# Adaptive-layernorm block with scanned linear attention and top-two expert routing

A Trainium2 kernel in raw Bass, and a series of changes to it. Each change is traced through the code, then its result is given.

The kernel runs five instruction queues that are ordered only by semaphores and by waits on counts. `part_a` takes 32 sequences through layer norm, attention and routing, and scatters each token's rows into per-expert lists in DRAM. `part_b` computes the shared expert, and `part_c` takes 36 groups of four 128-row tiles through the routed experts and scatters the results. `pipeline` writes the first steps and the tail out with integer counts and runs the middle as a hardware loop; each stage works at a fixed lag, so item n in one engine's stage meets item n in another's, in most cases through a count of n + 1. Buffers such as `xt`, `xtT`, `hid`, `hidT` and `h2` have two slots, picked by parity, and a writer waits until the reader two items back has finished.

## The inputs

The reference program's inputs, by name, type and shape:

~~~text
L0_attn_x: float32 [32, 256, 128]
L0_attn_W_qkv: float32 [128, 384]
L0_attn_b_qkv: float32 [384]
L0_attn_W_out: float32 [128, 128]
L0_attn_b_out: float32 [128]
L0_ffn_router_w: float32 [128, 16]
L0_ffn_expert_bias: float32 [16]
L0_ffn_shared_w1: float32 [1, 128, 512]
L0_ffn_shared_w2: float32 [1, 128, 512]
L0_ffn_shared_w3: float32 [1, 512, 128]
L0_ffn_routed_w1: float32 [16, 128, 128]
L0_ffn_routed_w2: float32 [16, 128, 128]
L0_ffn_routed_w3: float32 [16, 128, 128]
L0_c: float32 [32, 128]
L0_wmod: float32 [128, 768]
~~~

## The kernel

This version passes the check below. Parts that the changes do not touch are left out, as marked.

~~~python
from contextlib import ExitStack
import concourse.bass as bass
from concourse import mybir
F32 = mybir.dt.float32
BF16 = mybir.dt.bfloat16
U32 = mybir.dt.uint32
I32 = mybir.dt.int32
ALU = mybir.AluOpType
ACT = mybir.ActivationFunctionType
AX_X = mybir.AxisListType.X
P = 128
D = 128
NSEQ, L = 32, 256
TPS = L // P
NTILE = NSEQ * TPS
NTOK = NSEQ * L
H, E = 16, 8
NE, RH, TOPK = 16, 128, 2
SH = 512
SM = SH // P
EPS_FEAT, EPS_DEN, EPS_LN = 1e-4, 1e-6, 1e-5
QSCALE = float(E) ** -0.5
BSEQ = 2
BT = BSEQ * TPS
UNROLL = 2 * BSEQ
ROW = D + 4
C_ID, C_E1, C_G1, C_G2 = D, D + 1, D + 2, D + 3
CAP = NTOK + P
SURPLUS = NE * CAP
RT = NTOK * TOPK // P + NE
GT = 4
UNROLL_C = 4
NG = RT // GT
YROWS = NTOK * TOPK + 2 * NE * P
FC = 4
def adaln_block(nc, x, w_qkv, b_qkv, w_out, b_out, router_w, expert_bias,
                sw1, sw2, sw3, rw1, rw2, rw3, c, wmod, out):
    with ExitStack() as ctx:
        def sb(name, shape, dt=F32):
            return ctx.enter_context(nc.sbuf_tensor(name, shape, dt))
        def sem(name):
            return ctx.enter_context(nc.semaphore(name))
        lists = nc.dram_tensor("lists", [SURPLUS + NE * P, ROW], F32, kind="Internal").ap()
        routed = nc.dram_tensor("routed", [YROWS, D], F32, kind="Internal").ap()
# ... lines 45 to 54 left out
        sw3_sb = sb("sw3_sb", [P, SM, D])
        rw1_sb = sb("rw1_sb", [D, NE * RH])
        rw2_sb = sb("rw2_sb", [D, NE * RH])
        rw3_sb = sb("rw3_sb", [RH, NE * D])
        ident = sb("ident", [P, P])
        pick_f = sb("pick_f", [P, E, P])
# ... lines 61 to 63 left out
        ones = sb("ones", [P, L])
        eio = sb("eio", [P, NE])
        expert_base = sb("expert_base", [P, NE])
        tok_id = sb("tok_id", [P, NTILE])
# ... lines 68 to 71 left out
        c_silu = sb("c_silu", [NSEQ, D])
        cT = sb("cT", [D, NSEQ])
        mod = sb("mod", [D, 6, NSEQ])
        mod_abs = sb("mod_abs", [D, NSEQ])
        mod_sign = sb("mod_sign", [D, NSEQ])
        ga_bout = sb("ga_bout", [D, NSEQ])
        bcol = sb("bcol", [P, 4])
        q_bias = sb("q_bias", [P, 1])
        q_bias1 = sb("q_bias1", [P, 1])
        k_bias1 = sb("k_bias1", [P, 1])
        pool_note = sb("pool_note", [1, 1])
        carrier_dve = sb("carrier_dve", [1, 1])
        carrier_pool = sb("carrier_pool", [1, 1])
        stats = sb("stats", [P, 2, TPS, 6])
        mv1 = sb("mv1", [P, TPS, 2])
        var1 = sb("var1", [P, TPS])
        rstd1 = sb("rstd1", [P, TPS])
        pairs_a = sb("pairs_a", [P, 6, 2, L])
        xn1 = pairs_a[:, 0, :, :].rearrange("p b (a d) -> p b a d", a=TPS)
        xn2 = pairs_a[:, 1, :, :].rearrange("p b (a d) -> p b a d", a=TPS)
        hT = pairs_a[:, 2, :, :]
        singles_a = sb("singles_a", [P, 10, L])
        ex = singles_a[:, 0:2, :]
        feat = singles_a[:, 2:4, :]
        qk = pairs_a[:, 3, :, :]
# ... lines 97 to 148 left out
        W = FC * P
# ... lines 150 to 154 left out
        hidT = a_z[:, 6 * W:8 * W].rearrange("p (b t) -> p b t", b=2)
        xt = a_pairs[:, 0:2 * GT * ROW].rearrange("p (b j r) -> p b j r", b=2, r=ROW)
        yrow = a_pairs[:, 2 * GT * ROW:2 * GT * (ROW + D)].rearrange("p (b j d) -> p b j d", b=2, d=D)
        gb_abs, gb_sign = (a_z[:, k * W:(k + 1) * W].rearrange("p (k d) -> p k d", d=D) for k in range(2))
        sh_mul = sb("sh_mul", [P, FC, D])
        first = sb("first", [P, GT])
        gdiff = sb("gdiff", [P, GT])
        gsel = sb("gsel", [P, GT])
        gate = sb("gate", [P, UNROLL_C, GT])
        dest = sb("dest", [P, UNROLL_C, GT], U32)
        y0, y1, osum = (w[:, 0:2 * W].rearrange("p (b a d) -> p b a d", b=2, d=D)
                        for w in (rw1_sb, rw2_sb, rw3_sb))
        ps = ctx.enter_context(nc.psum_tensor("ps", [P, 8, 512], F32))
        p_hT = ps[:, 0, 0:L]
# ... lines 169 to 179 left out
        p_place = ps[:, 7, 320:320 + BT * NE].rearrange("p (a e) -> p a e", a=BT)
        p_total = ps[:, 7, 448:448 + NE]
        names = """w_attn w_mod w_shared w_routed bias_in c_in fill_ok ident_ok pick_ok sel_ok tri_ok
            consts_ok fill_zero fill_cols vconst_ok c_exp_ok c_chain c_silu_ok cT_ps cT_ok mod_ps mod_raw mod_ok
            mod_chain gb_ps gb_ok gb_chain bq_ok wout_zero surplus_out carry0_ok
            stats1 aggr1 veps1 rstd1_ok xn1_ok hT_ps hT_ok qk_ps v_ps exp_ok v_ok exmin_ok feat_ok qk_ok lnk_ok
            rk0_ok rkt_ok rk_ok ratio_ok rep_ps scan_ok z_ok den_ps deneps_ok rden_ok rdT_ps rdT_ok num_ps norm_ok
            att_ps attT_ok attb_ps x1_ok stats2 aggr2 veps2 rstd2_ok xn2_ok h2T_ps h2_ok log_ps
            rowh_ok rexp_ok sc1_ok sc_ok selb_ok top_ok topi_ok topf_ok onehot_ok chosen_ok gtmp_ok rowmeta_ok
            place_ps place_ok ptmp_ok pos_ok carry_ok
            tb cnt_ok tiles_ok fills_out sh_ps sh_act sh_gate sh_out_ps sh_half sh_mul
            xtT_ps xtT_ok hidT_ps hidT_ok hid_ps hid_act hid_ok y_ps y_ok first_ok gdiff_ok gsel_ok gate_ok dest_ok
            osum0 osum1 osum_ok carrier_a carrier_c""".split()
        s = {n: sem(n) for n in names}
        x_in = [sem(f"x_in{i}") for i in range(2)]
        copied = [sem(f"h2_copied{i}") for i in range(2)]
        scat = [sem(f"scattered{i}") for i in range(2)]
        xt_in = [sem(f"xt_in{i}") for i in range(2)]
        yout = [sem(f"y_scattered{i}") for i in range(2)]
        y_in = [sem(f"y_in{i}") for i in range(2)]
        o_out = [sem(f"out_written{i}") for i in range(2)]
        def need(eng, name, n):
            if not isinstance(n, int) or n > 0:
                eng.wait_ge(s[name] if isinstance(name, str) else name, n)
        def need_apart(eng, name, n):
            need(eng, name, n)
            if not isinstance(n, int):
                nc.vector.memset(carrier_dve[:, :], 0.0)
        def need_apart_pool(eng, name, n, written, times):
            need(eng, written, times)
            need(eng, name, n)
            nc.gpsimd.tensor_tensor(carrier_pool[:, :], eio[0:1, 0:1], eio[0:1, 0:1],
                                    ALU.add).then_inc(s[written], 1)
        LA, LB, LC, LD, LE, LR1, LR2 = 0, 1, 2, 3, 4, 5, 6
        LH, LO = 0, 1
        LT, LHID, LG, LY = 0, 1, 2, 3
        LX, LCOPY = 0, 7
        def pipeline(eng, step, count, unroll, lags, head):
            def written_out(t):
                step(t // unroll, t % unroll, lambda lag: 0 <= t - lag < count)
            for t in range(head):
                written_out(t)
            with eng.Fori(head // unroll, count // unroll, 1) as i:
                for u in range(unroll):
                    step(i, u, lambda lag: True)
            for t in range(count, count + lags):
                written_out(t)
        def part_a(eng, step, lags=LR2, head=2 * UNROLL):
            pipeline(eng, step, NSEQ, UNROLL, lags, head)
        def part_b(eng, step):
            pipeline(eng, step, NTILE // FC, 2, LO, 4)
        def part_c(eng, step):
            pipeline(eng, step, NG, UNROLL_C, LY, 2 * UNROLL_C)
        def seq(i, u, lag):
            return i * UNROLL + (u - lag)
        def item(i, u, lag):
            return i * 2 + (u - lag)
        def group(i, u, lag):
            return i * UNROLL_C + (u - lag)
        def turns(i, u, lag, every):
            return i * (UNROLL // every) + (u - lag) // every
        def ends_batch(u, lag):
            return (u - lag) % BSEQ == BSEQ - 1
        def rset(u, lag):
            return ((u - lag) % UNROLL) // BSEQ
        def batches(i, u, lag):
            return turns(i, u, lag, BSEQ) + 1
        def spread(ap, axis, n):
            shape = list(ap.shape)
            return ap.unsqueeze(axis).broadcast_to(shape[:axis] + [n] + shape[axis:])
        block = ctx.enter_context(nc.Block())
        @block.sync
        def _(sp):
# ... lines 253 to 269 left out
            sp.dma_start(lists[SURPLUS:SURPLUS + NE * P, :].rearrange("(p e) r -> p e r", p=P),
                         fill[:, :, :]).then_inc(s["surplus_out"], 16)
            def step(i, u, on):
                if on(LX) and not (isinstance(i, int) and i == 0 and u < 2):
                    n = turns(i, u, LX, 2)
                    need(sp, x_in[u % 2], n * 16)
                    sp.dma_start(resid[:, bass.ds(seq(i, u, LX) * TPS, TPS), :],
                                 x[bass.ds(seq(i, u, LX), 1)].rearrange("o (a p) d -> p (o a) d", p=P)
                                 ).then_inc(x_in[u % 2], 16)
                if on(LCOPY):
                    q, b = seq(i, u, LCOPY), (u - LCOPY) % 2
                    need(sp, "h2_ok", q + 1)
                    need(sp, copied[b], turns(i, u, LCOPY, 2) * 16)
                    sp.dma_start(h2T[:, bass.ds(q * L, L)], h2[:, b, :]).then_inc(copied[b], 16)
            part_a(sp, step, LCOPY, 3 * UNROLL)
            sp.dma_start(sw1_sb[:, :], sw1[0]).then_inc(s["w_shared"], 16)
            sp.dma_start(sw2_sb[:, :], sw2[0]).then_inc(s["w_shared"], 16)
            sp.dma_start(sw3_sb[:, :, :], sw3[0].rearrange("(m p) d -> p m d", p=P)).then_inc(s["w_shared"], 16)
            sp.dma_start(rw1_sb[:, :].rearrange("p (e r) -> p e r", e=NE),
                         rw1.rearrange("e d r -> d e r")).then_inc(s["w_routed"], 16)
            sp.dma_start(rw2_sb[:, :].rearrange("p (e r) -> p e r", e=NE),
                         rw2.rearrange("e d r -> d e r")).then_inc(s["w_routed"], 16)
            sp.dma_start(rw3_sb[:, :].rearrange("p (e d) -> p e d", e=NE),
                         rw3.rearrange("e r d -> r e d")).then_inc(s["w_routed"], 16)
            sp.wait_ge(s["fill_ok"], 2)
            sp.wait_ge(s["cnt_ok"], 1)
            with sp.Fori(0, NE, 1) as e:
                n = sp.value_load(cnt_i[0:1, bass.ds(e, 1)], min_val=0, max_val=NTOK)
                sp.dma_start(lists[bass.ds(n + e * CAP, P), :].rearrange("(p a) r -> p a r", a=1),
                             fill[:, bass.ds(e, 1), :]).then_inc(s["fills_out"], 16)
            sp.wait_ge(s["fills_out"], 16 * NE)
            sp.wait_ge(s["tiles_ok"], 1)
            for r in range(2):
                sp.wait_ge(scat[r], 16 * TOPK * BT * (NSEQ // BSEQ // 2))
            def load_group(g, par):
                for j in range(GT):
                    r0 = sp.value_load(row0_i[0:1, bass.ds(g * GT + j, 1)], min_val=0,
                                       max_val=SURPLUS + (NE - 1) * P)
                    sp.dma_start(xt[:, par, j:j + 1, :],
                                 lists[bass.ds(r0, P), :].rearrange("(p a) r -> p a r", a=1)
                                 ).then_inc(xt_in[par], 16)
            for par in range(2):
                load_group(par, par)
            with sp.Fori(1, NG // 2, 1) as i:
                for par in range(2):
                    need(sp, "gate_ok", i * 2 + par - 1)
                    need(sp, "dest_ok", i * 2 + par - 1)
                    need(sp, "xtT_ps", i * 2 + par - 1)
                    load_group(i * 2 + par, par)
            for r in range(2):
                sp.wait_ge(yout[r], 16 * GT * (NG // 2))
            def load_y(n, par):
                sp.dma_start(y0[:, par, :, :], routed[bass.ds(n * (FC * P), FC * P), :].rearrange(
                    "(a p) d -> p a d", p=P)).then_inc(y_in[par], 16)
                sp.dma_start(y1[:, par, :, :], routed[bass.ds(n * (FC * P) + NTOK, FC * P), :].rearrange(
                    "(a p) d -> p a d", p=P)).then_inc(y_in[par], 16)
            def store_out(n, par):
                sp.dma_start(out[bass.ds(n * 2, 2)].rearrange("b (a p) d -> p (b a) d", p=P),
                             osum[:, par, :, :]).then_inc(o_out[par], 16)
# ... lines 329 to 342 left out
        def _(gp):
# ... lines 344 to 352 left out
            g.iota(eio[:, :], [[1, NE]], base=0, channel_multiplier=0,
                   allow_small_or_imprecise_dtypes=True).then_inc(s["consts_ok"], 1)
            g.iota(expert_base[:, :], [[CAP, NE]], base=0, channel_multiplier=0,
                   allow_small_or_imprecise_dtypes=True).then_inc(s["consts_ok"], 1)
            g.iota(tok_id[:, :], [[P, NTILE]], base=NTOK, channel_multiplier=1,
                   allow_small_or_imprecise_dtypes=True).then_inc(s["consts_ok"], 1)
            g.iota(jio[:, :], [[1, RT]], base=0, channel_multiplier=0,
                   allow_small_or_imprecise_dtypes=True).then_inc(s["consts_ok"], 1)
            gp.wait_ge(s["ident_ok"], 1)
            g.affine_select(out=ident[:, :], in_=ident[:, :], compare_op=ALU.not_equal, fill=1.0, base=0,
                            pattern=[[-1, P]], channel_multiplier=1).then_inc(s["ident_ok"], 1)
            gp.wait_ge(s["pick_ok"], 1)
            g.affine_select(out=pick_f[:, :, :].rearrange("p f (h e) -> p f h e", e=E),
                            in_=pick_f[:, :, :].rearrange("p f (h e) -> p f h e", e=E),
                            compare_op=ALU.not_equal, fill=1.0, base=0,
                            pattern=[[-1, E], [-E, H], [0, E]], channel_multiplier=1).then_inc(s["pick_ok"], 1)
            gp.wait_ge(s["sel_ok"], 1)
            g.affine_select(out=head_sel[:, :], in_=head_sel[:, :], compare_op=ALU.is_ge, fill=0.0, base=0,
                            pattern=[[-E, 32]], channel_multiplier=1).then_inc(s["sel_ok"], 1)
            gp.wait_ge(s["sel_ok"], 2)
            g.affine_select(out=head_sel[:, :], in_=head_sel[:, :], compare_op=ALU.is_ge, fill=0.0, base=E - 1,
                            pattern=[[E, 32]], channel_multiplier=-1).then_inc(s["sel_ok"], 1)
            gp.wait_ge(s["tri_ok"], 1)
            g.affine_select(out=tri[:, :], in_=tri[:, :], compare_op=ALU.is_gt, fill=0.0, base=0,
                            pattern=[[1, P]], channel_multiplier=-1).then_inc(s["tri_ok"], 1)
            g.memset(fill[:, :, :], 0.0).then_inc(s["fill_zero"], 1)
            gp.wait_ge(s["fill_zero"], 1)
            g.memset(fill[:, :, C_E1:C_E1 + 1], -1.0).then_inc(s["fill_cols"], 1)
            g.iota(fill[:, :, C_ID:C_ID + 1].rearrange("p e a -> p (e a)"), [[P, NE]], base=NTOK * TOPK + NE * P,
                   channel_multiplier=1, allow_small_or_imprecise_dtypes=True).then_inc(s["fill_cols"], 1)
            gp.wait_ge(s["fill_cols"], 2)
            g.memset(pool_note[:, :], 0.0).then_inc(s["fill_ok"], 1)
            gp.wait_ge(s["surplus_out"], 16)
            g.iota(fill[:, :, C_ID:C_ID + 1].rearrange("p e a -> p (e a)"), [[P, NE]], base=NTOK * TOPK,
                   channel_multiplier=1, allow_small_or_imprecise_dtypes=True).then_inc(s["fill_ok"], 1)
            def step(i, u, on):
                if on(LA):
                    need(gp, "veps1", seq(i, u, LA) + 1)
                    g.tensor_tensor(rstd1[:, :], var1[:, :], minus_half[:, :], ALU.pow).then_inc(s["rstd1_ok"], 1)
                if on(LC):
                    q, b = seq(i, u, LC), (u - LC) % 2
                    need(gp, "qk_ok", q + 1)
                    need(gp, "num_ps", q - 1)
                    need(gp, "den_ps", q - 1)
                    for n, f in enumerate([E] + list(range(E))):
                        need(gp, "scan_ok", q * (E + 1) + n + 1)
                        g.tensor_tensor(z[:, b, f, :], state[:, b, f, :], qk[:, b, :],
                                        ALU.mult).then_inc(s["z_ok"], 1)
                if on(LD):
                    need(gp, "veps2", seq(i, u, LD) + 1)
                    g.tensor_tensor(rstd2[:, :], var2[:, :], minus_half[:, :], ALU.pow).then_inc(s["rstd2_ok"], 1)
                if on(LR2) and ends_batch(u, LR2):
                    r, n = rset(u, LR2), batches(i, u, LR2)
                    need(gp, "rowh_ok", n * BSEQ)
                    need(gp, "rowmeta_ok", n * 3)
                    need_apart_pool(gp, "pos_ok", n, "carrier_a", n - 1)
                    for j in range(BT):
                        for k in range(TOPK):
                            gp.indirect_dma_start(lists, bass.IndirectOffsetOnAxis(pos[:, r, k, j:j + 1], 0),
                                                  rows[:, r, j, :], None).then_inc(scat[r], 16)
            gp.wait_ge(s["consts_ok"], 7)
            part_a(gp, step)
            def put(i, u, on):
                if on(LY):
                    n, par = group(i, u, LY), (u - LY) % 2
                    need(gp, "y_ok", n + 1)
                    need_apart_pool(gp, "dest_ok", n + 1, "carrier_c", n)
                    for j in range(GT):
                        gp.indirect_dma_start(routed, bass.IndirectOffsetOnAxis(dest[:, (u - LY) % UNROLL_C, j:j + 1], 0),
                                              yrow[:, par, j, :], None).then_inc(yout[par], 16)
            gp.wait_ge(s["carrier_a"], NSEQ // BSEQ)
            part_c(gp, put)
        @block.scalar
        def _(act):
            a = nc.scalar
            act.wait_ge(s["c_in"], 16)
            a.activation(c_exp[:, :], c_sb[:, :], ACT.Exp, scale=-1.0).then_inc(s["c_exp_ok"], 1)
            def step(i, u, on):
                if on(LD):
                    q = seq(i, u, LD)
                    need(act, "rdT_ps", q + 1)
                    need(act, "norm_ok", q)
                    a.activation(rdenT[:, :], p_rdT, ACT.Copy).then_inc(s["rdT_ok"], 1)
                if on(LB):
                    q, b = seq(i, u, LB), (u - LB) % 2
                    need(act, "hT_ps", q + 1)
                    need(act, "mod_ok", 1)
                    need(act, "v_ps", q - 1)
                    a.activation(hT[:, b, :], p_hT, ACT.Identity, scale=mod[:, 1, bass.ds(q, 1)],
                                 bias=mod[:, 0, bass.ds(q, 1)]).then_inc(s["hT_ok"], 1)
                if on(LE):
                    q = seq(i, u, LE)
                    b = (u - LE) % 2
                    need(act, "h2T_ps", q + 1)
                    need(act, "log_ps", q - 1)
                    need(act, copied[b], turns(i, u, LE, 2) * 16)
                    a.activation(h2[:, b, :], p_h2T, ACT.Identity, scale=mod[:, 4, bass.ds(q, 1)],
                                 bias=mod[:, 3, bass.ds(q, 1)]).then_inc(s["h2_ok"], 1)
                if on(LD):
                    q = seq(i, u, LD)
                    need(act, "att_ps", q + 1)
                    need(act, "attb_ps", q)
                    a.activation(attT[:, :], p_att, ACT.Identity, scale=mod[:, 2, bass.ds(q, 1)],
                                 bias=ga_bout[:, bass.ds(q, 1)]).then_inc(s["attT_ok"], 1)
                if on(LB):
                    q, b = seq(i, u, LB), (u - LB) % 2
                    need(act, "qk_ps", q + 1)
                    need(act, "bq_ok", 3)
                    need(act, "feat_ok", q * 2)
                    a.activation(ex[:, 0, :], p_qk[:, 0, :], ACT.Exp, bias=q_bias[:, :]).then_inc(s["exp_ok"], 1)
                    a.activation(ex[:, 1, :], p_qk[:, 1, :], ACT.Exp, bias=bcol[:, 1:2]).then_inc(s["exp_ok"], 1)
                    need(act, "v_ps", q + 1)
                    need(act, "rep_ps", (q - 1) * 4)
                    a.activation(vT[:, b, :], p_v, ACT.Identity, bias=bcol[:, 2:3]).then_inc(s["v_ok"], 1)
                if on(LE):
                    q, r = seq(i, u, LE), rset(u, LE)
                    j = TPS * ((u - LE) % BSEQ)
                    need(act, "log_ps", q + 1)
                    need(act, scat[r], turns(i, u, LE, UNROLL) * (16 * TOPK * BT))
                    a.activation(rows[:, r, j:j + TPS, 0:D], p_back, ACT.Copy).then_inc(s["rowh_ok"], 1)
                    need(act, "sc1_ok", turns(i, u, LE, BSEQ) - 1)
                    a.activation(rexp[:, r, j:j + TPS, :], p_log, ACT.Exp, scale=-1.0).then_inc(s["rexp_ok"], 1)
                if on(LB):
                    q = seq(i, u, LB)
                    need(act, "feat_ok", q * 2 + 2)
                    a.activation(lnk[:, :], feat[:, 1, :], ACT.Ln).then_inc(s["lnk_ok"], 1)
                    need(act, "lnk_ok", q + 1)
                    need(act, "rk_ok", q)
                    a.activation(rk0[:, :], lnk[:, :], ACT.Exp, scale=-1.0).then_inc(s["rk0_ok"], 1)
            part_a(act, step)
            def shared(i, u, on):
                if on(LH):
                    for m in range(SM):
                        n = item(i, u, LH) * SM + m
                        need(act, "sh_ps", n + 1)
                        need(act, "sh_gate", n - 1)
                        a.activation(act_s[:, m % 2, :], ps[:, m % 2, :], ACT.Silu).then_inc(s["sh_act"], 1)
            part_b(act, shared)
            def experts(i, u, on):
                if on(LT):
                    n, par = group(i, u, LT), u % 2
                    need(act, "xtT_ps", n + 1)
                    need(act, "hid_ps", n - 1)
                    a.activation(xtT[:, par, :], ps[:, 0, :], ACT.Copy).then_inc(s["xtT_ok"], 1)
                if on(LG):
                    n, par = group(i, u, LG), (u - LG) % 2
                    need(act, "hidT_ps", n + 1)
                    need(act, "y_ps", n - 1)
                    a.activation(hidT[:, par, :], ps[:, 1, :], ACT.Copy).then_inc(s["hidT_ok"], 1)
                if on(LHID):
                    n, par = group(i, u, LHID), (u - LHID) % 2
                    need(act, "hid_ps", n + 1)
                    need(act, "hidT_ps", n - 1)
                    a.activation(hid[:, par, :], ps[:, 2 + 2 * par, :], ACT.Silu).then_inc(s["hid_act"], 1)
            part_c(act, experts)
        @block.tensor
        def _(pe):
            mm = nc.tensor.matmul
            pe.wait_ge(s["ident_ok"], 2)
            pe.wait_ge(s["c_silu_ok"], 1)
            nc.tensor.transpose(ps[:, 0, 0:NSEQ], c_silu[:, :], ident[0:NSEQ, 0:NSEQ]).then_inc(s["cT_ps"], 1)
            pe.wait_ge(s["cT_ok"], 1)
            pe.wait_ge(s["w_mod"], 16)
            for k in range(6):
                m = mm(ps[:, 1, k * NSEQ:(k + 1) * NSEQ], wmod_sb[:, k * D:(k + 1) * D], cT[:, :],
                       start=True, stop=True)
            m.then_inc(s["mod_ps"], 1)
            for n in range(NSEQ // 4):
                need(pe, "gb_ok", n - 1)
                for k in range(4):
                    q = 4 * n + k
                    m = mm(ps[:, 2 + n % 2, k * D:(k + 1) * D], cT[:, q:q + 1].broadcast_to([D, P]),
                           wmod_sb[:, 5 * D:6 * D], start=True, stop=True)
                m.then_inc(s["gb_ps"], 1)
            pe.wait_ge(s["gb_ok"], NSEQ // 4)
# ... lines 528 to 532 left out
            def pair(q, b, n):
                need(pe, "v_ok", q + 1)
                need(pe, "scan_ok", q * (E + 1) + (2 * n - 1) if n >= 2 else (q - 1) * (E + 1) + (2 * n + 7))
                for j in range(2):
                    m = mm(p_rep[:, n % 2, j * L:(j + 1) * L], pick_f[:, 2 * n + j, :], vT[:, b, :],
                           start=True, stop=True)
                m.then_inc(s["rep_ps"], 1)
            def step(i, u, on):
                if on(LC):
                    pair(seq(i, u, LC), (u - LC) % 2, 0)
# ... lines 543 to 578 left out
                if on(LB):
# ... lines 580 to 587 left out
                    m.then_inc(s["qk_ps"], 1)
                    mm(p_v, wqkv_sb[:, 2 * D:3 * D], hT[:, b, :], start=True, stop=True).then_inc(s["v_ps"], 1)
                if on(LC):
                    pair(seq(i, u, LC), (u - LC) % 2, 3)
# ... lines 592 to 624 left out
                if on(LC):
# ... lines 626 to 640 left out
                    m.then_inc(s["num_ps"], 1)
            part_a(pe, step)
            pe.wait_ge(s["w_shared"], 48)
            for b in range(2):
# ... lines 645 to 649 left out
            def shared(i, u, on):
                if on(LH):
                    c0 = item(i, u, LH)
                    for m_ in range(SM):
                        n = c0 * SM + m_
                        need(pe, "sh_act", n - 1)
                        need(pe, "sh_gate", n - 1)
                        for w, bank in ((sw1_sb, 0), (sw2_sb, 2)):
                            m = mm(ps[:, bank + m_ % 2, :], w[:, m_ * P:(m_ + 1) * P],
                                   h2T[:, bass.ds(c0 * (FC * P), FC * P)], start=True, stop=True)
                        m.then_inc(s["sh_ps"], 1)
                if on(LO):
                    n, par = item(i, u, LO), (u - LO) % 2
                    need(pe, "sh_gate", n * SM + SM)
                    need(pe, "sh_mul", n - 1)
                    for j in range(FC):
                        for m_ in range(SM):
                            m = mm(ps[:, 4 + par, j * D:(j + 1) * D], gate_s[:, par, m_, j * P:(j + 1) * P],
                                   sw3_sb[:, m_, :], start=(m_ == 0), stop=(m_ == SM - 1))
                    m.then_inc(s["sh_out_ps"], 1)
            part_b(pe, shared)
            pe.wait_ge(s["w_routed"], 48)
            pe.wait_ge(s["tiles_ok"], 1)
            pe.wait_ge(s["sh_act"], NTILE // FC * SM)
            pe.wait_ge(s["sh_gate"], NTILE // FC * SM)
            pe.wait_ge(s["sh_mul"], NTILE // FC)
            def experts(i, u, on):
                if on(LT):
                    n, par = group(i, u, LT), u % 2
                    need(pe, xt_in[par], (i * (UNROLL_C // 2) + u // 2 + 1) * (16 * GT))
                    need(pe, "xtT_ok", n)
                    for j in range(GT):
                        m = nc.tensor.transpose(ps[:, 0, j * P:(j + 1) * P], xt[:, par, j, 0:D], ident[:, :])
                    m.then_inc(s["xtT_ps"], 1)
                if on(LG):
                    n, par = group(i, u, LG), (u - LG) % 2
                    need(pe, "hid_ok", n + 1)
                    need(pe, "hidT_ok", n)
                    for j in range(GT):
                        m = nc.tensor.transpose(ps[:, 1, j * P:(j + 1) * P], hid[:, par, j * P:(j + 1) * P],
                                                ident[:, :])
                    m.then_inc(s["hidT_ps"], 1)
                if on(LHID):
                    n, par = group(i, u, LHID), (u - LHID) % 2
                    experts_of = [pe.value_load(et_i[0:1, bass.ds(n * GT + j, 1)], min_val=0, max_val=NE - 1)
                                  for j in range(GT)]
                    need(pe, "xtT_ok", n + 1)
                    need(pe, "hid_act", n - 1)
                    need(pe, "hid_ok", n - 1)
                    for j in range(GT):
                        for w, bank in ((rw1_sb, 2), (rw2_sb, 3)):
                            m = mm(ps[:, bank + 2 * par, j * P:(j + 1) * P], xtT[:, par, j * P:(j + 1) * P],
                                   w[:, bass.ds(experts_of[j] * RH, RH)], start=True, stop=True)
                    m.then_inc(s["hid_ps"], 1)
                if on(LY):
                    n, par = group(i, u, LY), (u - LY) % 2
                    experts_of = [pe.value_load(et_i[0:1, bass.ds(n * GT + j, 1)], min_val=0, max_val=NE - 1)
                                  for j in range(GT)]
                    need(pe, "hidT_ok", n + 1)
                    need(pe, "y_ok", n - 1)
                    for j in range(GT):
                        m = mm(ps[:, 6 + par, j * D:(j + 1) * D], hidT[:, par, j * P:(j + 1) * P],
                               rw3_sb[:, bass.ds(experts_of[j] * D, D)], start=True, stop=True)
                    m.then_inc(s["y_ps"], 1)
            part_c(pe, experts)
        @block.vector
        def _(ve):
            v = nc.vector
            tt, ts, stt = v.tensor_tensor, v.tensor_scalar, v.scalar_tensor_tensor
            ve.wait_ge(s["c_exp_ok"], 1)
            ts(c_exp[:, :], c_exp[:, :], 1.0, None, ALU.add).then_inc(s["c_chain"], 1)
            ve.wait_ge(s["c_chain"], 1)
            v.reciprocal(c_exp[:, :], c_exp[:, :]).then_inc(s["c_chain"], 1)
            ve.wait_ge(s["c_chain"], 2)
            tt(c_silu[:, :], c_sb[:, :], c_exp[:, :], ALU.mult).then_inc(s["c_silu_ok"], 1)
# ... lines 725 to 743 left out
            def gate_of(dst, src, mag, sign, n, name):
                ts(mag, src, -1.0, None, ALU.mult).then_inc(s[name], 1)
                ts(sign, src, 0.0, 2.0, ALU.is_ge, ALU.mult).then_inc(s[name], 1)
                ve.wait_ge(s[name], n + 2)
                tt(mag, mag, src, ALU.max).then_inc(s[name], 1)
                ts(sign, sign, -1.0, None, ALU.add).then_inc(s[name], 1)
                ve.wait_ge(s[name], n + 4)
                ts(mag, mag, 0.25, None, ALU.max).then_inc(s[name], 1)
                ve.wait_ge(s[name], n + 5)
                return tt(dst, mag, sign, ALU.mult)
# ... lines 754 to 767 left out
            def norm_stats(q, which, src, mv, var, names):
                st, ag, ep = names
                for j in range(TPS):
                    v.bn_stats(stats[:, which, j, :], src(j)).then_inc(s[st], 1)
                need_apart(ve, st, q * TPS + TPS)
                for j in range(TPS):
                    v.bn_aggr(mv[:, j, :], stats[:, which, j, :]).then_inc(s[ag], 1)
                need(ve, ag, q * TPS + TPS)
                ts(var[:, :], mv[:, :, 1:2].rearrange("p a b -> p (a b)"), EPS_LN, None, ALU.add).then_inc(s[ep], 1)
            def scan(q, b, f, data):
                v.tensor_tensor_scan(state[:, b, f, :], ratio[:, b, :], data, 0.0,
                                     ALU.mult, ALU.add).then_inc(s["scan_ok"], 1)
            def pair(q, b, n):
                need(ve, "rep_ps", q * 4 + n + 1)
                for j in range(2):
                    scan(q, b, 2 * n + j, p_rep[:, n % 2, j * L:(j + 1) * L])
            def step(i, u, on):
                if on(LC):
                    q, b = seq(i, u, LC), (u - LC) % 2
# ... lines 787 to 870 left out
            def q_c(i, u):
                return seq(i, u, LC)
# ... lines 873 to 902 left out
            def places(i, u):
                r, n = rset(u, LR2), batches(i, u, LR2)
                need(ve, "place_ps", n)
                need(ve, "carry_ok", n - 1)
                tt(place[:, :, :], p_place, spread(carry[:, :], 1, BT), ALU.add).then_inc(s["place_ok"], 1)
                need(ve, "place_ok", n)
                tt(ptmp[:, :, :, :], onehot[:, :, :, :], spread(place[:, :, :], 1, TOPK),
                   ALU.mult).then_inc(s["ptmp_ok"], 1)
                tt(carry[:, :], carry[:, :], p_total, ALU.add).then_inc(s["carry_ok"], 1)
                need(ve, "ptmp_ok", n)
                with nc.allow_low_precision(reason="whole numbers below 2^24, one term not zero"):
                    v.tensor_reduce(pos[:, r, :, :], ptmp[:, :, :, :], AX_X, ALU.add).then_inc(s["pos_ok"], 1)
            part_a(ve, step)
            links = [0]
            def link(ins):
                links[0] += 1
                ins.then_inc(s["tb"], 1)
                ve.wait_ge(s["tb"], links[0])
            ve.wait_ge(s["carry_ok"], NSEQ // BSEQ)
            link(tt(cnt[:, :], carry[:, :], expert_base[:, :], ALU.subtract))
            v.tensor_copy(cnt_i[:, :], cnt[:, :]).then_inc(s["cnt_ok"], 1)
# ... lines 924 to 966 left out
            def experts(i, u, on):
                if on(LHID):
                    n, par = group(i, u, LHID), (u - LHID) % 2
                    need(ve, "hid_act", n + 1)
                    need(ve, "hid_ps", n + 1)
                    tt(hid[:, par, :], hid[:, par, :], ps[:, 3 + 2 * par, :], ALU.mult).then_inc(s["hid_ok"], 1)
                    quad = (u - LHID) % UNROLL_C
                    e1, id2, g1, g2 = (xt[:, par, :, k:k + 1].rearrange("p j a -> p (j a)")
                                       for k in (C_E1, C_ID, C_G1, C_G2))
                    half = i * (UNROLL_C // 2) + (u - LHID) // 2
                    need(ve, xt_in[par], (half + 1) * (16 * GT))
                    need(ve, "gate_ok", n)
                    need(ve, "dest_ok", n)
                    tt(first[:, :], e1, et[:, bass.ds(n * GT, GT)], ALU.is_equal).then_inc(s["first_ok"], 1)
                    tt(gdiff[:, :], g1, g2, ALU.subtract).then_inc(s["gdiff_ok"], 1)
                    need(ve, "first_ok", n + 1)
                    need(ve, "gdiff_ok", n + 1)
                    tt(gsel[:, :], first[:, :], gdiff[:, :], ALU.mult).then_inc(s["gsel_ok"], 1)
                    need(ve, yout[par], (half - 1) * (16 * GT))
                    stt(out=dest[:, quad, :], in0=first[:, :], scalar=-float(NTOK), in1=id2,
                        op0=ALU.mult, op1=ALU.add).then_inc(s["dest_ok"], 1)
                    need(ve, "gsel_ok", n + 1)
                    need(ve, "y_ok", n - 3)
                    tt(gate[:, quad, :], gsel[:, :], g2, ALU.add).then_inc(s["gate_ok"], 1)
                if on(LY):
                    n, par = group(i, u, LY), (u - LY) % 2
                    need(ve, "y_ps", n + 1)
                    need(ve, yout[par], (i * (UNROLL_C // 2) + (u - LY) // 2) * (16 * GT))
                    tt(yrow[:, par, :, :], ps[:, 6 + par, :].rearrange("p (j d) -> p j d", d=D),
                       gate[:, (u - LY) % UNROLL_C, :].unsqueeze(2).broadcast_to([P, GT, D]), ALU.mult).then_inc(s["y_ok"], 1)
            ve.wait_ge(s["sh_mul"], NTILE // FC)
            part_c(ve, experts)
            def total(n, i, par):
                need(ve, y_in[par], i * 32 + 32)
                need(ve, o_out[par], i * 16)
                tt(osum[:, par, :, :], y0[:, par, :, :], y1[:, par, :, :], ALU.add).then_inc(s["osum0"], 1)
                need(ve, "osum0", n + 1)
                for k in range(2):
                    gb = gb_rows[:, bass.ds(n * 2 + k, 1), :].broadcast_to([P, TPS, D])
                    tt(osum[:, par, k * TPS:(k + 1) * TPS, :], osum[:, par, k * TPS:(k + 1) * TPS, :], gb,
                       ALU.mult).then_inc(s["osum1"], 1)
                need(ve, "osum1", n * 2 + 2)
                tt(osum[:, par, :, :], osum[:, par, :, :], resid[:, bass.ds(n * FC, FC), :],
                   ALU.add).then_inc(s["osum_ok"], 1)
            for par in range(2):
                total(par, 0, par)
# ... lines 1013 to 1015 left out
_INS = ["L0_attn_x", "L0_attn_W_qkv", "L0_attn_b_qkv", "L0_attn_W_out", "L0_attn_b_out", "L0_ffn_router_w",
        "L0_ffn_expert_bias", "L0_ffn_shared_w1", "L0_ffn_shared_w2", "L0_ffn_shared_w3", "L0_ffn_routed_w1",
        "L0_ffn_routed_w2", "L0_ffn_routed_w3", "L0_c", "L0_wmod"]
def kernel(**inputs):
# ... lines 1020 to 1024 left out
    for name in _INS:
        a = np.ascontiguousarray(inputs[name])
        arrays[f"in_{name}"] = a
        args.append(nc.dram_tensor(f"in_{name}", a.shape, mybir.dt.from_np(a.dtype), kind="ExternalInput").ap())
    args.append(nc.dram_tensor("out_x", (NSEQ, L, D), F32, kind="ExternalOutput").ap())
# ... lines 1030 to 1033 left out
~~~

## The check

Each version is built for the chip and then run in the instruction-level simulator with its race detector on. The run must end, and the outputs must be finite and agree with the reference within bounds. A version can fail by a data race (a PSUM bank conflict among them), a semaphore race, a deadlock, NaN or inf, wrong values, a read of memory that it has not written, or a refusal by the build. The simulator fills memory that was never written with NaN and refuses most reads of bytes that still belong to an earlier tile.

## Change 1, to the kernel above

~~~diff
--- before.py
+++ after.py
@@ -224,8 +224,8 @@
                     step(i, u, lambda lag: True)
             for t in range(count, count + lags):
                 written_out(t)
-        def part_a(eng, step, lags=LR2, head=2 * UNROLL):
-            pipeline(eng, step, NSEQ, UNROLL, lags, head)
+        def part_a(eng, step, lags=LR2):
+            pipeline(eng, step, NSEQ, UNROLL, lags, 2 * UNROLL)
         def part_b(eng, step):
             pipeline(eng, step, NTILE // FC, 2, LO, 4)
         def part_c(eng, step):
@@ -281,7 +281,7 @@
                     need(sp, "h2_ok", q + 1)
                     need(sp, copied[b], turns(i, u, LCOPY, 2) * 16)
                     sp.dma_start(h2T[:, bass.ds(q * L, L)], h2[:, b, :]).then_inc(copied[b], 16)
-            part_a(sp, step, LCOPY, 3 * UNROLL)
+            part_a(sp, step, LCOPY)
             sp.dma_start(sw1_sb[:, :], sw1[0]).then_inc(s["w_shared"], 16)
             sp.dma_start(sw2_sb[:, :], sw2[0]).then_inc(s["w_shared"], 16)
             sp.dma_start(sw3_sb[:, :, :], sw3[0].rearrange("(m p) d -> p m d", p=P)).then_inc(s["w_shared"], 16)
@@ -490,17 +490,17 @@
             part_b(act, shared)
             def experts(i, u, on):
                 if on(LT):
-                    n, par = group(i, u, LT), u % 2
+                    n, par = item(i, u, LT), u % 2
                     need(act, "xtT_ps", n + 1)
                     need(act, "hid_ps", n - 1)
                     a.activation(xtT[:, par, :], ps[:, 0, :], ACT.Copy).then_inc(s["xtT_ok"], 1)
                 if on(LG):
-                    n, par = group(i, u, LG), (u - LG) % 2
+                    n, par = item(i, u, LG), (u - LG) % 2
                     need(act, "hidT_ps", n + 1)
                     need(act, "y_ps", n - 1)
                     a.activation(hidT[:, par, :], ps[:, 1, :], ACT.Copy).then_inc(s["hidT_ok"], 1)
                 if on(LHID):
-                    n, par = group(i, u, LHID), (u - LHID) % 2
+                    n, par = item(i, u, LHID), (u - LHID) % 2
                     need(act, "hid_ps", n + 1)
                     need(act, "hidT_ps", n - 1)
                     a.activation(hid[:, par, :], ps[:, 2 + 2 * par, :], ACT.Silu).then_inc(s["hid_act"], 1)
~~~

`part_a` loses its `head` argument, so the sync queue writes out `2 * UNROLL` steps, and the scalar queue's three `experts` stages compute `n` with `item` instead of `group`. Two things are to be checked: whether the sync queue's `copied` waits are valid from the loop's first pass, and whether the `xtT_ps`, `hidT_ps` and `hid_ps` waits cover the group that each activation reads.

With a head of 8, `on(LCOPY)` holds in the sync queue's head only at t = 7. The loop starts at `i` = 2, where the sequence index is 1 to 4 for `u` = 0 to 3, and `turns(i, u, LCOPY, 2) * 16` gives 0, 16, 16 and 32: sixteen per earlier copy from the same slot. The `copied` waits hold.

In the scalar queue `item` advances 2 per pass of four groups. It equals `group` while `i` = 0. At `i` = 1, `u` = 0, `LG` handles group 2 with `n` = 0: it waits for `hidT_ps` 1 in place of 3, and `need(act, "y_ps", n - 1)` gets -1 and emits nothing. It then writes `hidT[:, 0, :]`, a part of `a_z`, which PE's `LY` of group 0 reads. The furthest PE point the scalar queue has awaited is `hid_ps` 3, and PE issues that `LHID` ahead of `LY` of group 0.

`LT` of that step is short too, `xtT_ps` 3 for 5, but its read of bank 0 collides only with PE's group-4 transposes, which stand behind `LY` of group 0. The `hidT` overwrite is unordered against its reader.

Verdict: it fails with a data race.

Result: the version failed with a data race.

~~~text
RaceCondition: Single-core race (core 0)
WRITE(z) without proper synchronization with prior op READ(z) which is PE instruction #2008, but this WRITE is only synchronized with PE instructions through #2007.
Prior Instruction I-3973 :  PE Matmult out=[dt.float32@ps_set+3072:[[4096, 128], [1, 128]]] in=[dt.float32@rw3_sb_set:R[PE_tmp_3971][[2048, 128], [1, 128]], dt.float32@z_set+3072:[[4608, 128], [1, 128]]] start_tensor_calc=True stop_tensor_calc=True tile_size=(128, 128) tile_position=(0, 0) 
Current Instruction I-2168 : ACT Activation wait:S[hidT_ps]>=1 out=[dt.float32@z_set+3072:[[4608, 128], [1, 512]]] in=[dt.float32@ps_set+512:[[4096, 128], [1, 512]], 0, 1, 0] func=ActivationFunctionType.Copy  update:S[hidT_ok]++1
~~~

## Change 2, to the kernel above

~~~diff
--- before.py
+++ after.py
@@ -490,12 +490,12 @@
             part_b(act, shared)
             def experts(i, u, on):
                 if on(LT):
-                    n, par = group(i, u, LT), u % 2
+                    n, par = item(i, u, LT), u % 2
                     need(act, "xtT_ps", n + 1)
                     need(act, "hid_ps", n - 1)
                     a.activation(xtT[:, par, :], ps[:, 0, :], ACT.Copy).then_inc(s["xtT_ok"], 1)
                 if on(LG):
-                    n, par = group(i, u, LG), (u - LG) % 2
+                    n, par = item(i, u, LG), (u - LG) % 2
                     need(act, "hidT_ps", n + 1)
                     need(act, "y_ps", n - 1)
                     a.activation(hidT[:, par, :], ps[:, 1, :], ACT.Copy).then_inc(s["hidT_ok"], 1)
~~~

In the scalar queue's `experts`, the `LT` and `LG` stages compute `n` with `item` instead of `group`, while `LHID` keeps `group`. Two things are to be checked: whether the `xtT_ps` wait in `LT` covers the transposes whose result is read from `ps[:, 0, :]`, and whether the `hidT_ps` wait in `LG` covers those whose result is read from `ps[:, 1, :]`.

PE raises `xtT_ps` once per group, so group 4's transposes are done at 5. At `i` = 1, `u` = 0 the scalar queue's `LT` handles group 4 with `item` = 2 and waits for `xtT_ps` 3; the step before it had already passed 4. The copy from `ps[:, 0, :]` is ordered behind group 3's transposes but not behind group 4's, so this wait does not cover its group. The access it conflicts with, PE's write of bank 0 for group 4, stands in PE's queue behind `LY` of group 0.

The next stage of the same step is `LG`, for group 2, with `item` = 0. It waits for `hidT_ps` 1 where group 2 needs 3, and `need(act, "y_ps", n - 1)` receives -1, so no wait is emitted; with `n` = 2 the count is 1. The activation writes `hidT[:, 0, :]`, inside `a_z`, the slot that PE's `LY` matmuls of group 0 read. The furthest PE point awaited so far is `hid_ps` 3, from `LHID` of group 2, and PE's step places `LY` of group 0 after it. Nothing orders that read before the overwrite.

Verdict: it fails with a data race.

Result: the version failed with a data race.

~~~text
RaceCondition: Single-core race (core 0)
WRITE(z) without proper synchronization with prior op READ(z) which is PE instruction #2008, but this WRITE is only synchronized with PE instructions through #2007.
Prior Instruction I-4005 :  PE Matmult out=[dt.float32@ps_set+3072:[[4096, 128], [1, 128]]] in=[dt.float32@rw3_sb_set:R[PE_tmp_4003][[2048, 128], [1, 128]], dt.float32@z_set+3072:[[4608, 128], [1, 128]]] start_tensor_calc=True stop_tensor_calc=True tile_size=(128, 128) tile_position=(0, 0) 
Current Instruction I-2187 : ACT Activation wait:S[hidT_ps]>=1 out=[dt.float32@z_set+3072:[[4608, 128], [1, 512]]] in=[dt.float32@ps_set+512:[[4096, 128], [1, 512]], 0, 1, 0] func=ActivationFunctionType.Copy  update:S[hidT_ok]++1
~~~

## Change 3, to the kernel above

~~~diff
--- before.py
+++ after.py
@@ -81,7 +81,6 @@
         k_bias1 = sb("k_bias1", [P, 1])
         pool_note = sb("pool_note", [1, 1])
         carrier_dve = sb("carrier_dve", [1, 1])
-        carrier_pool = sb("carrier_pool", [1, 1])
         stats = sb("stats", [P, 2, TPS, 6])
         mv1 = sb("mv1", [P, TPS, 2])
         var1 = sb("var1", [P, TPS])
@@ -189,7 +188,7 @@
             place_ps place_ok ptmp_ok pos_ok carry_ok
             tb cnt_ok tiles_ok fills_out sh_ps sh_act sh_gate sh_out_ps sh_half sh_mul
             xtT_ps xtT_ok hidT_ps hidT_ok hid_ps hid_act hid_ok y_ps y_ok first_ok gdiff_ok gsel_ok gate_ok dest_ok
-            osum0 osum1 osum_ok carrier_a carrier_c""".split()
+            osum0 osum1 osum_ok""".split()
         s = {n: sem(n) for n in names}
         x_in = [sem(f"x_in{i}") for i in range(2)]
         copied = [sem(f"h2_copied{i}") for i in range(2)]
@@ -204,12 +203,10 @@
         def need_apart(eng, name, n):
             need(eng, name, n)
             if not isinstance(n, int):
-                nc.vector.memset(carrier_dve[:, :], 0.0)
-        def need_apart_pool(eng, name, n, written, times):
-            need(eng, written, times)
-            need(eng, name, n)
-            nc.gpsimd.tensor_tensor(carrier_pool[:, :], eio[0:1, 0:1], eio[0:1, 0:1],
-                                    ALU.add).then_inc(s[written], 1)
+                if eng.engine == nc.vector.engine:
+                    nc.vector.memset(carrier_dve[:, :], 0.0)
+                else:
+                    nc.gpsimd.tensor_tensor(pool_note[:, :], eio[0:1, 0:1], eio[0:1, 0:1], ALU.add)
         LA, LB, LC, LD, LE, LR1, LR2 = 0, 1, 2, 3, 4, 5, 6
         LH, LO = 0, 1
         LT, LHID, LG, LY = 0, 1, 2, 3
@@ -224,8 +221,8 @@
                     step(i, u, lambda lag: True)
             for t in range(count, count + lags):
                 written_out(t)
-        def part_a(eng, step, lags=LR2, head=2 * UNROLL):
-            pipeline(eng, step, NSEQ, UNROLL, lags, head)
+        def part_a(eng, step, lags=LR2):
+            pipeline(eng, step, NSEQ, UNROLL, lags, 2 * UNROLL)
         def part_b(eng, step):
             pipeline(eng, step, NTILE // FC, 2, LO, 4)
         def part_c(eng, step):
@@ -281,7 +278,7 @@
                     need(sp, "h2_ok", q + 1)
                     need(sp, copied[b], turns(i, u, LCOPY, 2) * 16)
                     sp.dma_start(h2T[:, bass.ds(q * L, L)], h2[:, b, :]).then_inc(copied[b], 16)
-            part_a(sp, step, LCOPY, 3 * UNROLL)
+            part_a(sp, step, LCOPY)
             sp.dma_start(sw1_sb[:, :], sw1[0]).then_inc(s["w_shared"], 16)
             sp.dma_start(sw2_sb[:, :], sw2[0]).then_inc(s["w_shared"], 16)
             sp.dma_start(sw3_sb[:, :, :], sw3[0].rearrange("(m p) d -> p m d", p=P)).then_inc(s["w_shared"], 16)
@@ -405,7 +402,7 @@
                     r, n = rset(u, LR2), batches(i, u, LR2)
                     need(gp, "rowh_ok", n * BSEQ)
                     need(gp, "rowmeta_ok", n * 3)
-                    need_apart_pool(gp, "pos_ok", n, "carrier_a", n - 1)
+                    need_apart(gp, "pos_ok", n)
                     for j in range(BT):
                         for k in range(TOPK):
                             gp.indirect_dma_start(lists, bass.IndirectOffsetOnAxis(pos[:, r, k, j:j + 1], 0),
@@ -416,11 +413,10 @@
                 if on(LY):
                     n, par = group(i, u, LY), (u - LY) % 2
                     need(gp, "y_ok", n + 1)
-                    need_apart_pool(gp, "dest_ok", n + 1, "carrier_c", n)
+                    need_apart(gp, "dest_ok", n + 1)
                     for j in range(GT):
                         gp.indirect_dma_start(routed, bass.IndirectOffsetOnAxis(dest[:, (u - LY) % UNROLL_C, j:j + 1], 0),
                                               yrow[:, par, j, :], None).then_inc(yout[par], 16)
-            gp.wait_ge(s["carrier_a"], NSEQ // BSEQ)
             part_c(gp, put)
         @block.scalar
         def _(act):
~~~

`need_apart_pool`, `carrier_pool` and their semaphores are removed; `need_apart` serves both engines, writing `pool_note` on GpSimd only for non-integer counts, and the sync queue's `part_a` head becomes `2 * UNROLL`. Two things are to be checked: whether successive writes of `pool_note` are ordered as the race detector requires, and whether each indirect DMA reads `pos` or `dest` only after the awaited count is reached.

In `need_apart` the GpSimd branch writes `pool_note` and carries no `.then_inc`. It is emitted only for non-integer counts, so in `part_c` it starts with the loop at `i` = 2: `u` = 0 writes for group 5, `u` = 1 for group 6. Between those writes the queue waits for `y_ok` 7 and `dest_ok` 7, both raised by VectorE. VectorE's own `yout` waits for group 6 reach the scatters of groups 0, 2 and 4, all issued before the write for group 5. No wait stands for that write's completion.

The Trainium skill's page "GPSIMD Engine Reference" says that completion gates what waits on an instruction's semaphore and does not hold back the next Pool instruction. The race detector finds two unordered writes of one cell. A chip is not harmed: one Q7 core serves partition 0, taking the second write after its share of the first, and no printed line reads the cell.

For `pos` and `dest`, `need(eng, name, n)` is emitted for integers and expressions alike, ahead of the indirect DMAs on the same queue, so that place holds. `pool_note` does not.

Verdict: it fails with a data race.

Result: the version failed with a data race.

~~~text
RaceCondition: Single-core race (core 0)
WRITE(pool_note) without proper synchronization with prior op WRITE(pool_note) which is Pool instruction #540, but this WRITE is only synchronized with Pool instructions through #503.
Prior Instruction I-1350 :  PL TensorTensor wait:S[dest_ok]>=R[Pool_tmp_1346] out=[dt.float32@pool_note_set:[[1, 1], [1, 1]]] in=[dt.float32@eio_set:[[16, 1], [1, 1]], dt.float32@eio_set:[[16, 1], [1, 1]]] op=AluOpType.add 
Current Instruction I-1367 :  PL TensorTensor wait:S[dest_ok]>=R[Pool_tmp_1363] out=[dt.float32@pool_note_set:[[1, 1], [1, 1]]] in=[dt.float32@eio_set:[[16, 1], [1, 1]], dt.float32@eio_set:[[16, 1], [1, 1]]] op=AluOpType.add 
~~~

## Change 4, to the kernel above

~~~diff
--- before.py
+++ after.py
@@ -224,8 +224,8 @@
                     step(i, u, lambda lag: True)
             for t in range(count, count + lags):
                 written_out(t)
-        def part_a(eng, step, lags=LR2, head=2 * UNROLL):
-            pipeline(eng, step, NSEQ, UNROLL, lags, head)
+        def part_a(eng, step, lags=LR2):
+            pipeline(eng, step, NSEQ, UNROLL, lags, 2 * UNROLL)
         def part_b(eng, step):
             pipeline(eng, step, NTILE // FC, 2, LO, 4)
         def part_c(eng, step):
@@ -281,7 +281,7 @@
                     need(sp, "h2_ok", q + 1)
                     need(sp, copied[b], turns(i, u, LCOPY, 2) * 16)
                     sp.dma_start(h2T[:, bass.ds(q * L, L)], h2[:, b, :]).then_inc(copied[b], 16)
-            part_a(sp, step, LCOPY, 3 * UNROLL)
+            part_a(sp, step, LCOPY)
             sp.dma_start(sw1_sb[:, :], sw1[0]).then_inc(s["w_shared"], 16)
             sp.dma_start(sw2_sb[:, :], sw2[0]).then_inc(s["w_shared"], 16)
             sp.dma_start(sw3_sb[:, :, :], sw3[0].rearrange("(m p) d -> p m d", p=P)).then_inc(s["w_shared"], 16)
@@ -490,17 +490,17 @@
             part_b(act, shared)
             def experts(i, u, on):
                 if on(LT):
-                    n, par = group(i, u, LT), u % 2
+                    n, par = item(i, u, LT), u % 2
                     need(act, "xtT_ps", n + 1)
                     need(act, "hid_ps", n - 1)
                     a.activation(xtT[:, par, :], ps[:, 0, :], ACT.Copy).then_inc(s["xtT_ok"], 1)
                 if on(LG):
-                    n, par = group(i, u, LG), (u - LG) % 2
+                    n, par = item(i, u, LG), (u - LG) % 2
                     need(act, "hidT_ps", n + 1)
                     need(act, "y_ps", n - 1)
                     a.activation(hidT[:, par, :], ps[:, 1, :], ACT.Copy).then_inc(s["hidT_ok"], 1)
                 if on(LHID):
-                    n, par = group(i, u, LHID), (u - LHID) % 2
+                    n, par = item(i, u, LHID), (u - LHID) % 2
                     need(act, "hid_ps", n + 1)
                     need(act, "hidT_ps", n - 1)
                     a.activation(hid[:, par, :], ps[:, 2 + 2 * par, :], ACT.Silu).then_inc(s["hid_act"], 1)
@@ -675,8 +675,8 @@
             pe.wait_ge(s["sh_mul"], NTILE // FC)
             def experts(i, u, on):
                 if on(LT):
-                    n, par = group(i, u, LT), u % 2
-                    need(pe, xt_in[par], (i * (UNROLL_C // 2) + u // 2 + 1) * (16 * GT))
+                    n, par = item(i, u, LT), u % 2
+                    need(pe, xt_in[par], (i + 1) * (16 * GT))
                     need(pe, "xtT_ok", n)
                     for j in range(GT):
                         m = nc.tensor.transpose(ps[:, 0, j * P:(j + 1) * P], xt[:, par, j, 0:D], ident[:, :])
~~~

`part_a` fixes its head at `2 * UNROLL`, the scalar queue's `experts` stages and the tensor queue's `LT` compute `n` with `item`, and the `xt_in` wait becomes `(i + 1) * (16 * GT)`. Two things are to be checked: whether that `xt_in` wait covers the loads of the group being transposed, and whether the scalar queue's `hid_ps` wait covers the matmuls that its `Silu` reads.

`load_group` issues `GT` = 4 DMAs of 16 each, so `xt_in[0]` reads 64 after group 0 and 128 after group 2, which reuses slot 0. PE's `LT` meets group 2 at `i` = 0, `u` = 2. There `(i + 1) * (16 * GT)` is 64, which group 0's load alone satisfies. The sync queue loads group 2 only after `gate_ok` 1, and VectorE raises that after waiting for `hid_ps` 1, the end of PE's `LHID` of group 0. PE goes from that `LHID` straight to `LT` of group 2, as `LY` is still off. So the transposes read `xt[:, 0, 0, 0:D]` while it holds group 0's rows. The load of group 2 then writes the same bytes of `a_pairs`, having awaited `xtT_ps` 1 and `gate_ok` 1; neither covers that read.

The scalar queue's `hid_ps` wait uses `item`, which equals `group` while `i` = 0. At `i` = 1, `u` = 0, `LHID` handles group 3 with `n` = 1 and waits for 2 where 4 is needed. That wait is short as well, but it lies at step 4, and the `xt` conflict arises at step 2.

Verdict: it fails with a data race.

Result: the version failed with a data race.

~~~text
RaceCondition: Single-core race (core 0)
WRITE(pairs_a) without proper synchronization with prior op READ(pairs_a) which is PE instruction #1976, but this WRITE is only synchronized with PE instructions through #1975. The current op is SDMA packets on HWDGE queue of SP (qSPDynamicHW) engines 0,1,2,3,4,5,6,7,8,9,10,11,12,13,14,15 (#112 on engine 0).
Prior Instruction I-3753 :  PE Matmult wait:S[xtT_ok]>=2 out=[dt.float32@ps_set:[[4096, 128], [1, 128]]] in=[dt.float32@ident_set:[[128, 128], [1, 128]], dt.float32@pairs_a_set:[[3072, 128], [1, 128]]] start_tensor_calc=True stop_tensor_calc=True is_transpose=True tile_size=(128, 128) tile_position=(0, 0) 
[cut]
~~~

## Change 5, to the kernel above

~~~diff
--- before.py
+++ after.py
@@ -281,7 +281,7 @@
                     need(sp, "h2_ok", q + 1)
                     need(sp, copied[b], turns(i, u, LCOPY, 2) * 16)
                     sp.dma_start(h2T[:, bass.ds(q * L, L)], h2[:, b, :]).then_inc(copied[b], 16)
-            part_a(sp, step, LCOPY, 3 * UNROLL)
+            part_a(sp, step, LCOPY)
             sp.dma_start(sw1_sb[:, :], sw1[0]).then_inc(s["w_shared"], 16)
             sp.dma_start(sw2_sb[:, :], sw2[0]).then_inc(s["w_shared"], 16)
             sp.dma_start(sw3_sb[:, :, :], sw3[0].rearrange("(m p) d -> p m d", p=P)).then_inc(s["w_shared"], 16)
~~~

The sync queue's call of `part_a` drops its explicit `3 * UNROLL` head and takes the default of `2 * UNROLL`, so its loop starts one pass earlier. Two things are to be checked: whether every step in the loop has a valid, non-negative sequence index at lag `LCOPY`, and whether the `copied` waits in the loop's first pass have counts that order the reuse of `h2`.

The sync queue's head is now 8 written-out steps, t = 0 to 7, and `LCOPY` is 7. In the head `on(LCOPY)` holds only at t = 7, for sequence 0. The loop runs `i` = 2 to 7, so t = 8 to 31, and `seq(i, u, LCOPY)` runs from 1 to 24. The tail, t = 32 to 38, copies sequences 25 to 31. All 32 sequences are copied once, and no index in the loop is negative.

In the pass `i` = 2 the slots for `u` = 0 to 3 are 1, 0, 1, 0, and `turns(i, u, LCOPY, 2)` is 4 - 4, 4 - 3, 4 - 3 and 4 - 2. The waits are for 0, 16, 16 and 32, which is 16 for each earlier copy from that slot; the 0 belongs to sequence 1, the first user of slot 1. `need(sp, "h2_ok", q + 1)` orders each copy behind the scalar queue's write. That writer's own `need(act, copied[b], turns(i, u, LE, 2) * 16)` counts the same completed copies before it overwrites `h2[:, b, :]`, so reuse is ordered on both sides.

Verdict: it passes the check.

Result: the version passed the check.

## Change 6, to the kernel above

~~~diff
--- before.py
+++ after.py
@@ -500,7 +500,7 @@
                     need(act, "y_ps", n - 1)
                     a.activation(hidT[:, par, :], ps[:, 1, :], ACT.Copy).then_inc(s["hidT_ok"], 1)
                 if on(LHID):
-                    n, par = group(i, u, LHID), (u - LHID) % 2
+                    n, par = item(i, u, LHID), (u - LHID) % 2
                     need(act, "hid_ps", n + 1)
                     need(act, "hidT_ps", n - 1)
                     a.activation(hid[:, par, :], ps[:, 2 + 2 * par, :], ACT.Silu).then_inc(s["hid_act"], 1)
@@ -675,14 +675,14 @@
             pe.wait_ge(s["sh_mul"], NTILE // FC)
             def experts(i, u, on):
                 if on(LT):
-                    n, par = group(i, u, LT), u % 2
-                    need(pe, xt_in[par], (i * (UNROLL_C // 2) + u // 2 + 1) * (16 * GT))
+                    n, par = item(i, u, LT), u % 2
+                    need(pe, xt_in[par], (i + 1) * (16 * GT))
                     need(pe, "xtT_ok", n)
                     for j in range(GT):
                         m = nc.tensor.transpose(ps[:, 0, j * P:(j + 1) * P], xt[:, par, j, 0:D], ident[:, :])
                     m.then_inc(s["xtT_ps"], 1)
                 if on(LG):
-                    n, par = group(i, u, LG), (u - LG) % 2
+                    n, par = item(i, u, LG), (u - LG) % 2
                     need(pe, "hid_ok", n + 1)
                     need(pe, "hidT_ok", n)
                     for j in range(GT):
~~~

The scalar queue's `LHID` stage and the tensor queue's `LT` and `LG` stages compute `n` with `item` instead of `group`, and the `xt_in` wait becomes `(i + 1) * (16 * GT)`. Two things are to be checked: whether the `hid_ok` wait in `LG` covers the product that its transposes read from `hid`, and whether the `xt_in` wait covers all loads of the group that `LT` transposes.

VectorE raises `hid_ok` once per group, after the product is in `hid[:, par, :]`. While `i` = 0, `item` equals `group`, so PE's `LG` waits for 1 and 2 for groups 0 and 1, as it should. At `i` = 1, `u` = 0 it handles group 2 with `n` = 0 and waits for `hid_ok` 1; the most PE has awaited before is 2, and group 2's product is the third. This wait falls short, at step 4.

The `xt_in` wait falls short at step 2. Each load adds 4 × 16 = 64, so `xt_in[0]` is 64 after group 0 and 128 after group 2 in the same slot. For group 2, `i` = 0 and `u` = 2, `(i + 1) * (16 * GT)` is 64, met by group 0's load. The sync queue loads group 2 after `gate_ok` 1 and `xtT_ps` 1, and `gate_ok` follows PE's `LHID` of group 0. PE passes from that `LHID` directly to the transposes of group 2. They read slot 0 with group 0's rows in it, and the load then overwrites those bytes with no wait on that read.

Verdict: it fails with a data race.

Result: the version failed with a data race.

~~~text
RaceCondition: Single-core race (core 0)
WRITE(pairs_a) without proper synchronization with prior op READ(pairs_a) which is PE instruction #1976, but this WRITE is only synchronized with PE instructions through #1975. The current op is SDMA packets on HWDGE queue of SP (qSPDynamicHW) engines 0,1,2,3,4,5,6,7,8,9,10,11,12,13,14,15 (#112 on engine 0).
Prior Instruction I-3786 :  PE Matmult wait:S[xtT_ok]>=2 out=[dt.float32@ps_set:[[4096, 128], [1, 128]]] in=[dt.float32@ident_set:[[128, 128], [1, 128]], dt.float32@pairs_a_set:[[3072, 128], [1, 128]]] start_tensor_calc=True stop_tensor_calc=True is_transpose=True tile_size=(128, 128) tile_position=(0, 0) 
[cut]
~~~
